# A change to a kernel

A Trainium2 kernel in Tile for eight cores. Each change is traced through the code before it is run; then its result is given, and at the end why.

## The inputs

From the reference program:

~~~python
kernel_name = 'mk_adaln_d1_jaxref_r8_7c7725'
~~~

The reference program's inputs, by name, type and shape, before any split over the cores:

~~~text
L0_attn_x: bfloat16 [8, 256, 256]
L0_attn_W_qkv: bfloat16 [8192, 256]
L0_attn_W_z: bfloat16 [4096, 256]
L0_attn_W_b: bfloat16 [32, 256]
L0_attn_W_a: bfloat16 [32, 256]
L0_attn_conv_w: bfloat16 [8192, 1, 4]
L0_attn_dt_bias: bfloat16 [32]
L0_attn_A_log: bfloat16 [32]
L0_attn_norm_w: bfloat16 [128]
L0_attn_W_out: bfloat16 [256, 4096]
L0_ffn_gate_w: bfloat16 [16, 256]
L0_ffn_W1: bfloat16 [16, 176, 256]
L0_ffn_W2: bfloat16 [16, 256, 176]
L0_ffn_W3: bfloat16 [16, 176, 256]
L0_ffn_Ws1: bfloat16 [352, 256]
L0_ffn_Ws2: bfloat16 [256, 352]
L0_ffn_Ws3: bfloat16 [352, 256]
L0_c: bfloat16 [8, 256]
L0_wmod: bfloat16 [256, 1536]
~~~

## The kernel

This version passes the check below.

~~~python
import concourse.bass as bass
import concourse.tile as tile
from concourse import mybir
from concourse.kernels.custom_comms.mesh import tile_mesh_allgather_device, tile_mesh_alltoall_device
BF = mybir.dt.bfloat16
F32 = mybir.dt.float32
ALU = mybir.AluOpType
ACT = mybir.ActivationFunctionType
ALL = ("core_a", "core_b", "hbm")
GROUPS = [list(range(8))]
P = 128
NB = 8
BLK = 396
VTB = 10
def input_shard_spec():
    return {
        "L0_attn_x": (ALL, None, None),
        "L0_attn_W_z": (ALL, None),
        "L0_attn_W_b": (ALL, None),
        "L0_attn_W_a": (ALL, None),
        "L0_attn_dt_bias": (ALL,),
        "L0_attn_A_log": (ALL,),
        "L0_attn_W_out": (None, ALL),
        "L0_ffn_W1": (ALL, None, None),
        "L0_ffn_W2": (ALL, None, None),
        "L0_ffn_W3": (ALL, None, None),
        "L0_ffn_Ws1": (ALL, None),
        "L0_ffn_Ws2": (None, ALL),
        "L0_ffn_Ws3": (ALL, None),
        "L0_c": (ALL, None),
    }
def kernel(tc, ins, outs):
    nc = tc.nc
    out = outs[0]
    V, S, G, PE, SY = nc.vector, nc.scalar, nc.gpsimd, nc.tensor, nc.sync
    pid = SY.partition_id()
    import contextlib
    with contextlib.ExitStack() as st:
        cp = st.enter_context(tc.tile_pool(name="const", bufs=1))
        wp = st.enter_context(tc.tile_pool(name="wts", bufs=1))
        big = st.enter_context(tc.tile_pool(name="big", bufs=1))
        wk = st.enter_context(tc.tile_pool(name="work", bufs=2))
        sm = st.enter_context(tc.tile_pool(name="small", bufs=4))
        ps = st.enter_context(tc.psum_pool(name="ps", bufs=1))
        dr = st.enter_context(tc.tile_pool(name="dr", bufs=1, space=bass.MemoryType.DRAM))
        prep_cm = tc.tile_pool(name="prep", bufs=1)
        pp_ = prep_cm.__enter__()
        def pst(shape, dt, tag, bufs):
            return ps.tile(shape, dt, tag=tag, bufs=bufs, name="ps_" + tag)
        def psA(dt=F32, n=512):
            return pst([P, n], dt, "A", 3)
        def psB(dt=F32, n=512):
            return pst([P, n], dt, "B", 4)
        def psC(dt=F32, n=512):
            return pst([P, n], dt, "C", 1)
        def bc(ap, n):
            return ap.unsqueeze(len(ap.shape)).to_broadcast([*ap.shape, n])
        def tt(eng, o, a, b, op):
            return eng.tensor_tensor(out=o, in0=a, in1=b, op=op)
        cT = cp.tile([P, 2], BF, name="cT")
        S.dma_start(out=cT[:], in_=ins["L0_c"][0].rearrange("(k p) -> p k", p=P))
        wmod = pp_.tile([P, 2, 1536], BF, name="wmod")
        wmv = ins["L0_wmod"].rearrange("(k p) n -> p k n", p=P)
        S.dma_start(out=wmod[:, :, 0:512], in_=wmv[:, :, 0:512])
        x_sb = cp.tile([P, 2, 256], BF, name="x_sb")
        SY.dma_start(out=x_sb[:], in_=ins["L0_attn_x"][0].rearrange("(k p) d -> p k d", p=P))
        zw = sm.tile([P, 1], F32, name="zw", bufs=1)
        V.memset(zw[:], 0.0)
        S.activation(out=zw[:], in_=zw[:], func=ACT.Tanh)
        wqn = pp_.tile([P, 8, 256], BF, name="wqn")
        cwn = cp.tile([P, 8, 4], BF, name="cwn")
        Wq = ins["L0_attn_W_qkv"]
        Cw = ins["L0_attn_conv_w"]
        for base, n, m in ((2048, 256, 2), (0, 256, 0), (4096, 512, 4)):
            k = n // P
            SY.dma_start(out=wqn[:, m : m + k, :], in_=Wq[bass.ds(pid * n + base, n), :].rearrange("(m p) h -> p m h", p=P))
            SY.dma_start(out=cwn[:, m : m + k, :], in_=Cw[bass.ds(pid * n + base, n), :, :].rearrange("(m p) o j -> p m (o j)", p=P))
        nab = pp_.tile([24, 256], BF, name="nab")
        SY.dma_start(out=nab[0:4, :], in_=ins["L0_attn_W_b"][:, :])
        SY.dma_start(out=nab[4:8, :], in_=ins["L0_attn_W_a"][:, :])
        SY.dma_start(out=nab[8:24, :], in_=ins["L0_ffn_gate_w"][:, :])
        bias8 = cp.tile([P, 8], BF, name="bias8")
        V.memset(bias8[:], 0.0)
        SY.dma_start(out=bias8[:, 4:8], in_=ins["L0_attn_dt_bias"][:].unsqueeze(0).to_broadcast([P, 4]))
        alog = cp.tile([P, 4], BF, name="alog")
        SY.dma_start(out=alog[:], in_=ins["L0_attn_A_log"][:].unsqueeze(0).to_broadcast([P, 4]))
        nw = cp.tile([P, 1], BF, name="nw")
        SY.dma_start(out=nw[:], in_=ins["L0_attn_norm_w"][:].unsqueeze(1))
        wzn = pp_.tile([P, 4, 256], BF, name="wzn")
        SY.dma_start(out=wzn[:], in_=ins["L0_attn_W_z"].rearrange("(m p) h -> p m h", p=P))
        won = pp_.tile([P, 2, 512], BF, name="won")
        SY.dma_start(out=won[:], in_=ins["L0_attn_W_out"].rearrange("(m p) h -> p m h", p=P))
        SY.dma_start(out=wmod[:, :, 512:1536], in_=wmv[:, :, 512:1536])
        w13n = []
        for wname, sname in (("L0_ffn_W1", "L0_ffn_Ws1"), ("L0_ffn_W3", "L0_ffn_Ws3")):
            t = pp_.tile([P, 4, 256], BF, name="n" + wname)
            w = ins[wname].rearrange("e i d -> (e i) d")
            s = ins[sname]
            SY.dma_start(out=t[:, 0:2, :], in_=w[0:256, :].rearrange("(m p) d -> p m d", p=P))
            SY.dma_start(out=t[0:96, 2, :], in_=w[256:352, :])
            SY.dma_start(out=t[96:128, 2, :], in_=s[0:32, :])
            SY.dma_start(out=t[0:12, 3, :], in_=s[32:44, :])
            w13n.append(t)
        w2n = pp_.tile([P, 2, BLK], BF, name="w2n")
        for e in range(2):
            SY.dma_start(out=w2n[:, :, 176 * e : 176 * e + 176], in_=ins["L0_ffn_W2"][e].rearrange("(k p) i -> p k i", p=P))
        SY.dma_start(out=w2n[:, :, 352:396], in_=ins["L0_ffn_Ws2"].rearrange("(k p) i -> p k i", p=P))
        idf = cp.tile([P, P], F32, name="idf")
        G.memset(idf[:], 1.0)
        G.affine_select(out=idf[:], in_=idf[:], pattern=[[-1, P]], compare_op=ALU.is_equal, fill=0.0, base=0, channel_multiplier=1)
        ident = cp.tile([P, P], BF, name="ident")
        V.tensor_copy(out=ident[:], in_=idf[:])
        triu = cp.tile([P, P], F32, name="triu")
        G.memset(triu[:], 1.0)
        G.affine_select(out=triu[:], in_=triu[:], pattern=[[1, P]], compare_op=ALU.is_ge, fill=0.0, base=0, channel_multiplier=-1)
        mneg = cp.tile([P, P], BF, name="mneg")
        V.tensor_scalar(out=mneg[:], in0=triu[:], scalar1=-1.0, scalar2=1e30, op0=ALU.add, op1=ALU.mult)
        selid = cp.tile([P, 32], BF, name="selid")
        tt(V, selid[:], ident[:, 0:32], ident[:, 32:64], ALU.add)
        tt(V, selid[:], selid[:], ident[:, 64:96], ALU.add)
        ones1 = cp.tile([P, 1], BF, name="ones1")
        V.memset(ones1[:], 1.0)
        cneg = cp.tile([P, 32], F32, name="cneg")
        V.memset(cneg[:], -0.5)
        cpos = cp.tile([P, 32], F32, name="cpos")
        V.memset(cpos[:], 0.5)
        th_c = sm.tile([P, 2], F32, name="th_c")
        S.activation(out=th_c[:], in_=cT[:], func=ACT.Tanh, scale=0.5)
        sc_c = sm.tile([P, 2], F32, name="sc_c")
        V.scalar_tensor_tensor(out=sc_c[:], in0=th_c[:], scalar=1.0, in1=cT[:], op0=ALU.add, op1=ALU.mult)
        csil = cp.tile([P, 2, 2, P], BF, name="csil")
        V.tensor_scalar(out=csil[:, 0], in0=bc(sc_c[:], P), scalar1=0.5, scalar2=None, op0=ALU.mult)
        V.scalar_tensor_tensor(out=csil[:, 1], in0=bc(sc_c[:], P), scalar=0.5, in1=csil[:, 0], op0=ALU.mult, op1=ALU.subtract)
        modB = cp.tile([P, 4, 256], F32, name="modB")
        def modmm(i):
            pm = psA()
            for k in range(4):
                PE.matmul(pm[:], lhsT=csil[:, k // 2, k % 2, :], rhs=wmod[:, k % 2, 512 * i : 512 * i + 512], start=k == 0, stop=k == 3)
            return pm
        def modpart(i):
            pm = modmm(i)
            S.copy(out=modB[:, 2 * i - 2 : 2 * i, :].rearrange("p a b -> p (a b)"), in_=pm[:])
        def plus1(i):
            V.tensor_scalar_add(out=modB[:, i, :], in0=modB[:, i, :], scalar1=1.0)
        def gatesign(i):
            sg = sm.tile([P, 256], F32, name="f256", bufs=4)
            V.tensor_scalar(out=sg[:], in0=modB[:, i, :], scalar1=0.0, scalar2=2.0, op0=ALU.is_ge, op1=ALU.mult)
            ab = sm.tile([P, 256], F32, name="f256", bufs=4)
            V.scalar_tensor_tensor(out=ab[:], in0=modB[:, i, :], scalar=-1.0, in1=modB[:, i, :], op0=ALU.mult, op1=ALU.max)
            V.tensor_scalar(out=modB[:, i, :], in0=ab[:], scalar1=0.25, scalar2=None, op0=ALU.max)
            V.scalar_tensor_tensor(out=modB[:, i, :], in0=sg[:], scalar=-1.0, in1=modB[:, i, :], op0=ALU.add, op1=ALU.mult)
        def ln_stats(src):
            st6 = sm.tile([P, 6], F32, name="st6")
            V.bn_stats(out=st6[:], in_=src)
            mv = sm.tile([P, 2], F32, name="mv")
            V.bn_aggr(out=mv[:], in_=st6[:])
            ve = sm.tile([P, 1], F32, name="ve")
            V.tensor_scalar_add(out=ve[:], in0=mv[:, 1:2], scalar1=1e-5)
            rs = sm.tile([P, 1], F32, name="rs")
            tt(G, rs[:], ve[:], cneg[:, 0:1], ALU.pow)
            return mv, rs
        def ln_norm(src, mv, rs):
            t1 = sm.tile([P, 256], F32, name="f256", bufs=4)
            V.tensor_scalar(out=t1[:], in0=src, scalar1=mv[:, 0:1], scalar2=rs[:], op0=ALU.subtract, op1=ALU.mult)
            return t1
        xn = [ln_norm(x_sb[:, k, :], *ln_stats(x_sb[:, k, :])) for k in range(2)]
        pm0 = modmm(0)
        hT = cp.tile([P, 2, 260], BF, name="hT")
        V.memset(hT[:, :, 0:4], 0.0)
        for k in range(2):
            t2 = sm.tile([P, 256], F32, name="f256", bufs=4)
            V.scalar_tensor_tensor(out=t2[:], in0=pm0[:, 256:512], scalar=1.0, in1=xn[k][:], op0=ALU.add, op1=ALU.mult)
            hb = sm.tile([P, 256], BF, name="hb", bufs=2)
            tt(V, hb[:], pm0[:, 0:256], t2[:], ALU.add)
            pt = psC(BF, 256)
            for d in range(2):
                PE.transpose(pt[:, P * d : P * d + P], hb[:, P * d : P * d + P], ident[:])
            hcp = V.tensor_copy(out=hT[:, :, 4 + P * k : 4 + P * k + P], in_=pt[:].rearrange("p (d t) -> p d t", d=2))
        hA = big.tile([P, NB, 520], BF, name="hA")
        tile_mesh_allgather_device(tc, hA[:], hT[:].rearrange("p d t -> p (d t)"), "R p f -> S p R f", replica_groups=GROUPS)
        hAv = hA[:].rearrange("p b (d t) -> p b d t", d=2)
        WTs = [wp.tile([P, 2, 4, 512], BF, name=f"WT{i}", tag=f"WT{i}") for i in range(2)]
        def wt(d, j, m):
            return WTs[m // 4][:, d, j, P * (m % 4) : P * (m % 4) + P]
        DG = {}
        def dgprep(m):
            DG[m] = pp_.tile([P, 4, P], BF, name="dg", bufs=6)
            tt(G, DG[m][:], ident[:].unsqueeze(1).to_broadcast([P, 4, P]), bc(cwn[:, m, :], P), ALU.mult)
        def wtprep(m):
            dg = DG[m]
            for d in range(2):
                pw = psB()
                PE.matmul(pw[:], lhsT=wqn[:, m, P * d : P * d + P], rhs=dg[:].rearrange("p a b -> p (a b)"), start=True, stop=True)
                o = WTs[m // 4][:, d, :, P * (m % 4) : P * (m % 4) + P]
                i_ = pw[:].rearrange("p (j c) -> p j c", j=4)
                if d and m in (2, 3):
                    V.tensor_copy(out=o, in_=i_)
                else:
                    S.copy(out=o, in_=i_)
        with tc.issue_after(hcp.ins):
            for m in (2, 3):
                dgprep(m)
                wtprep(m)
            for m in (0, 1, 4, 5, 6, 7):
                dgprep(m)
        L = {}
        Es = [big.tile([P, 32, 130], BF, name=f"E{c}", tag=f"E{c}") for c in range(2)]
        with tc.issue_after(hcp.ins):
            for c in range(2):
                G.memset(Es[c][:, :, 0:1], 0.0)
            for n in ("T32d", "T32t"):
                L[n, 0] = L[n, 1] = big.tile([P, 32, P], BF, name=n)
                G.memset(L[n, 0][:], 0.0)
        wab = wp.tile([P, 2, 24], BF, name="wab")
        pt = psC(BF, 48)
        for d in range(2):
            PE.transpose(pt[:, 24 * d : 24 * d + 24], nab[:, P * d : P * d + P], ident[0:24, 0:24])
        V.tensor_copy(out=wab[:], in_=pt[:].rearrange("p (d c) -> p d c", d=2))
        def weave(*lists):
            items = []
            for li, l in enumerate(lists):
                for i, f in enumerate(l):
                    items.append(((i + 0.5) / len(l), li, f))
            items.sort(key=lambda t: (t[0], t[1]))
            for _, _, f in items:
                f()
        def skew(n, stages):
            steps = []
            last = max(d for d, _ in stages)
            for t in range(n + last):
                for d, fn in sorted(stages, key=lambda s: -s[0]):
                    if 0 <= t - d < n:
                        steps.append(lambda fn=fn, b=t - d: fn(b))
            return steps
        expA = cp.tile([P, 4], F32, name="expA")
        xab = cp.tile([P, 16, 8], F32, name="xab")
        xabs = cp.tile([P, 16, 8], F32, name="xabs")
        l1 = cp.tile([P, 16, 8], F32, name="l1")
        lnb = cp.tile([P, 16, 4], F32, name="lnb")
        ld = cp.tile([P, 16, 4], F32, name="ld")
        gh = cp.tile([P, 2, 2, 32], F32, name="gh")
        sc2 = cp.tile([P, 2, 32], F32, name="sc2")
        gm = cp.tile([P, 32], F32, name="gm")
        rows = cp.tile([P, 2, 2, 3, 32], BF, name="rows")
        r1 = cp.tile([P, 2, 2, 32], F32, name="r1")
        gT = cp.tile([96, 2, 2, P], BF, name="gT")
        def gate_logits():
            S.activation(out=expA[:], in_=alog[:], func=ACT.Exp)
            pab = psC(F32, 128)
            for c in range(2):
                for b in range(NB):
                    i = (c * 8 + b) * 8
                    for d in range(2):
                        PE.matmul(pab[:, i : i + 8], lhsT=hAv[:, b, d, 4 + P * c : 4 + P * c + P], rhs=wab[:, d, 0:8], start=d == 0, stop=d == 1)
            tt(V, xab[:], pab[:].rearrange("p (i j) -> p i j", j=8), bias8[:].unsqueeze(1).to_broadcast([P, 16, 8]), ALU.add)
            S.activation(out=xabs[:], in_=xab[:], func=ACT.Abs)
            S.activation(out=xabs[:], in_=xabs[:], func=ACT.Exp, scale=-1.0)
            S.activation(out=l1[:], in_=xabs[:], func=ACT.Ln, bias=1.0)
            V.scalar_tensor_tensor(out=lnb[:], in0=xab[:, :, 0:4], scalar=0.0, in1=l1[:, :, 0:4], op0=ALU.min, op1=ALU.subtract)
            V.scalar_tensor_tensor(out=ld[:], in0=xab[:, :, 4:8], scalar=0.0, in1=l1[:, :, 4:8], op0=ALU.max, op1=ALU.add)
            V.scalar_tensor_tensor(out=ld[:], in0=ld[:], scalar=-1.0, in1=expA[:].unsqueeze(1).to_broadcast([P, 16, 4]), op0=ALU.mult, op1=ALU.mult)
        def gate_cumsum():
            pg = psC(F32, 64)
            PE.matmul(pg[:], lhsT=triu[:], rhs=ld[:].rearrange("p i j -> p (i j)"), start=True, stop=True)
            ldv = ld[:].rearrange("p (c b) j -> p c (b j)", c=2)
            lnbv = lnb[:].rearrange("p (c b) j -> p c (b j)", c=2)
            V.tensor_copy(out=gh[:, :, 0, :], in_=pg[:].rearrange("p (c u) -> p c u", c=2))
            tt(V, gh[:, :, 1, :], lnbv, gh[:, :, 0, :], ALU.subtract)
            tt(V, gm[:], gh[:, 1, 0, :], ldv[:, 1, :], ALU.subtract)
            S.activation(out=sc2[:, 0, :], in_=gm[:], func=ACT.Exp)
            S.activation(out=sc2[:, 1, :], in_=gh[:, 1, 0, :], func=ACT.Exp)
            V.tensor_copy(out=rows[:, :, :, 0, :], in_=gh[:])
            tt(V, r1[:], gh[:], rows[:, :, :, 0, :], ALU.subtract)
            V.tensor_copy(out=rows[:, :, :, 1, :], in_=r1[:])
            tt(V, r1[:], r1[:], rows[:, :, :, 1, :], ALU.subtract)
            V.tensor_copy(out=rows[:, :, :, 2, :], in_=r1[:])
            V.tensor_scalar(out=sc2[:], in0=sc2[:], scalar1=-1.0, scalar2=None, op0=ALU.mult)
        def gate_rows():
            pt = psC(BF, 512)
            for c in range(2):
                for w in range(2):
                    i = (c * 2 + w) * P
                    PE.transpose(pt[0:96, i : i + P], rows[:, c, w, :, :].rearrange("p a b -> p (a b)"), ident[:])
            V.tensor_copy(out=gT[:], in_=pt[0:96, :].rearrange("p (c w t) -> p c w t", c=2, w=2))
        WzT = wp.tile([P, 2, 512], BF, name="WzT")
        WoT = wp.tile([P, 4, 256], BF, name="WoT")
        nwf = cp.tile([P, 1], F32, name="nwf")
        WX = 4 * BLK + 1024
        wx = dr.tile([NB, P, WX], BF, name="wx")
        w2l = big.tile([96, 256], BF, name="w2l")
        def expert_prep():
            wxm = pp_.tile([P, WX], BF, name="wxm")
            G.memset(wxm[:, 4 * BLK + 768 :], 0.0)
            for w in range(2):
                for d in range(2):
                    pt = psA(BF, 512)
                    for k in range(4):
                        r = P if k < 3 else 12
                        PE.transpose(pt[:, P * k : P * k + r], w13n[w][0:r, k, P * d : P * d + P], ident[0:r, 0:r])
                    o = (2 * w + d) * BLK
                    S.copy(out=wxm[:, o : o + BLK], in_=pt[:, 0:BLK])
            for k in range(4):
                r = P if k < 3 else 12
                pt = psA(BF, 256)
                for d in range(2):
                    PE.transpose(pt[0:r, P * d : P * d + P], w2n[:, d, P * k : P * k + r], ident[:])
                o = 4 * BLK + 256 * k
                S.copy(out=wxm[0:r, o : o + 256], in_=pt[0:r, :])
            tile_mesh_allgather_device(tc, wx[:], wxm[:], "R p f -> S R p f", replica_groups=GROUPS)
            SY.dma_start(out=w2l[:], in_=wx[:, 0:12, 4 * BLK + 768 :])
        def proj_prep():
            for i in (1, 2):
                modpart(i)
            for d in range(2):
                pt = psA(BF, 512)
                for m in range(4):
                    PE.transpose(pt[:, P * m : P * m + P], wzn[:, m, P * d : P * d + P], ident[:])
                S.copy(out=WzT[:, d, :], in_=pt[:])
            G.tensor_scalar(out=nwf[:], in0=nw[:], scalar1=11.313708498984761, scalar2=None, op0=ALU.mult)
            for d in range(2):
                pt = psA(BF, 512)
                for m in range(4):
                    PE.transpose(pt[:, P * m : P * m + P], won[:, d, P * m : P * m + P], ident[:])
                S.activation(out=WoT[:, :, P * d : P * d + P], in_=pt[:].rearrange("p (m c) -> p m c", m=4), func=ACT.Copy, scale=nwf[:])
        def open_late():
            prep_cm.__exit__(None, None, None)
            late_ = st.enter_context(tc.tile_pool(name="late", bufs=1, reuse_waits="tile"))
            L["late"] = late_
            L["Kw"] = late_.tile([P, 32, P], BF, name="Kw")
            L["Sst"] = late_.tile([P, 32, P], BF, name="Sst")
        class Ph:
            pass
        PH = []
        for c in range(2):
            ph = Ph()
            ph.c, ph.off, ph.E = c, 4 + P * c, Es[c]
            ph.Vt = [None] * NB
            PH.append(ph)
        def decay(ph, b):
            c = ph.c
            pe = psB()
            PE.matmul(pe[:], lhsT=ident[:], rhs=mneg[:].unsqueeze(1).to_broadcast([P, 4, P]), start=True, stop=False)
            for j in range(4):
                u = 4 * b + j
                o = pe[:, P * j : P * j + P]
                PE.matmul(o, lhsT=selid[0:96, u : u + 1].to_broadcast([96, P]), rhs=gT[:, c, 0, :], start=False, stop=False)
                PE.matmul(o, lhsT=gT[:, c, 1, :], rhs=selid[0:96, u : u + 1].to_broadcast([96, P]), start=False, stop=j == 3)
            S.activation(out=ph.E[:, 4 * b : 4 * b + 4, 1:129], in_=pe[:].rearrange("p (j t) -> p j t", j=4), func=ACT.Exp)
        FIRST = {}
        def qk_steps(ph):
            off = ph.off
            ph.n2 = sm.tile([P, 8, 2], F32, name="n2", bufs=2)
            ph.ninv = sm.tile([P, 8, 2], F32, name="ninv", bufs=2)
            ph.inv = sm.tile([P, 8, 2], F32, name="inv", bufs=2)
            ph.nn = sm.tile([P, 8, 2], F32, name="nn_", bufs=2)
            ph.ks, ph.qs = [None, None], [None, None]
            pns = {}
            def proj(bh, kh, w):
                lst = (ph.ks, ph.qs)[w]
                if lst[bh] is None:
                    lst[bh] = big.tile([P, 2, 512], BF, name="kq"[w] + "T", bufs=4 - w)
                    if w == 0:
                        pns[bh] = psC(F32, 8)
                m = 2 + kh if w == 0 else kh
                pp = psA()
                for j in range(4):
                    for d in range(2):
                        mm = PE.matmul(
                            pp[:], lhsT=wt(d, j, m),
                            rhs=hAv[:, 4 * bh : 4 * bh + 4, d, off - 3 + j : off - 3 + j + P],
                            start=j == 0 and d == 0, stop=j == 3 and d == 1,
                        )
                FIRST.setdefault("k", mm)
                if w == 0:
                    S.copy(out=lst[bh][:, kh, :], in_=pp[:])
                    ksq = wk.tile([P, 512], BF, name="ksq", bufs=2)
                    if ph.c:
                        S.activation(out=ksq[:], in_=lst[bh][:, kh, :], func=ACT.Square)
                    else:
                        tt(V, ksq[:], lst[bh][:, kh, :], lst[bh][:, kh, :], ALU.mult)
                    for b in range(4):
                        PE.matmul(pns[bh][:, 2 * b + kh : 2 * b + kh + 1], lhsT=ksq[:, P * b : P * b + P], rhs=ones1[:], start=True, stop=True)
                else:
                    S.activation(out=lst[bh][:, kh, :], in_=pp[:], func=ACT.Copy, scale=-1.0)
            def norms(bh):
                sl = slice(4 * bh, 4 * bh + 4)
                V.tensor_scalar(out=ph.n2[:, sl, :], in0=pns[bh][:].rearrange("p (b k) -> p b k", k=2), scalar1=1e-24, scalar2=None, op0=ALU.max)
                V.reciprocal(out=ph.inv[:, sl, :], in_=ph.n2[:, sl, :])
                V.tensor_scalar(out=ph.ninv[:, sl, :], in0=ph.inv[:, sl, :], scalar1=-1.0, scalar2=None, op0=ALU.mult)
                tt(G, ph.nn[:, sl, :], ph.n2[:, sl, :], cpos[:, 0:8].rearrange("p (b k) -> p b k", k=2), ALU.pow)
            ksteps, qsteps = [], []
            for bh in range(2):
                for kh in range(2):
                    ksteps.append(lambda bh=bh, kh=kh: proj(bh, kh, 0))
                    qsteps.append(lambda bh=bh, kh=kh: proj(bh, kh, 1))
                ksteps.append(lambda bh=bh: norms(bh))
            return ksteps, qsteps
        def kq_alloc(ph):
            ph.AT = big.tile([P, 32, P], BF, name=f"AT{ph.c}", tag=f"AT{ph.c}")
            ph.el = big.tile([P, 32], BF, name="el", bufs=2)
        def gram(ph, b, w):
            k_, r_ = ph.ks[b // 4], (ph.ks, ph.qs)[w][b // 4]
            q = slice(P * (b % 4), P * (b % 4) + P)
            pk = psC(F32, 256) if ph.c and w else psB(F32, 256)
            for kh in range(2):
                PE.matmul(pk[:, P * kh : P * kh + P], lhsT=k_[:, kh, q], rhs=r_[:, kh, q], start=True, stop=True)
            KQ = wk.tile([P, 2, P], BF, name="KQ", bufs=3)
            if (ph.c, w) != (1, 0):
                tt(V, KQ[:], pk[:].rearrange("p (k t) -> p k t", k=2), bc(ph.ninv[:, b, :], P), ALU.mult)
                return KQ
            for kh in range(2):
                S.activation(out=KQ[:, kh], in_=pk[:, P * kh : P * kh + P], func=ACT.Copy, scale=ph.ninv[:, b, kh : kh + 1])
            return KQ
        def kkmat(ph, b):
            KQ = gram(ph, b, 0)
            us = slice(4 * b, 4 * b + 4)
            tt(G if ph.c else V, ph.AT[:, us, :].rearrange("p (k q) t -> p k q t", k=2), KQ[:].unsqueeze(2).to_broadcast([P, 2, 2, P]), ph.E[:, us, 0:P].rearrange("p (k q) t -> p k q t", k=2), ALU.mult)
            if ph.c == 0:
                V.tensor_copy(out=ph.el[:, us], in_=ph.E[:, us, 128])
        def kqmat(ph, b):
            KQ = gram(ph, b, 1)
            p_o = ph.E[:, 4 * b : 4 * b + 4, 1 : P + 1].rearrange("p (k q) t -> p k q t", k=2)
            tt(G, p_o, KQ[:].unsqueeze(2).to_broadcast([P, 2, 2, P]), p_o, ALU.mult)
        def elim_steps(ph):
            AT = ph.AT
            s = {}
            X = V
            def ext(r):
                if r == 0:
                    s["Ad"] = big.tile([P, 32, 32], BF, name="Ad", tag=f"y{ph.c}")
                    s["AU"] = big.tile([P, 32, 32], BF, name="AU", bufs=2)
                q = slice(32 * r, 32 * r + 32)
                V.tensor_copy(out=s["Ad"][q, :, :], in_=AT[q, :, q])
                G.memset(AT[q, :, q], 0.0)
            def turn():
                V.transpose(out=s["AU"][:], in_=s["Ad"][:].rearrange("p u t -> p t u"))
                s["TU"] = big.tile([P, 32, 32], F32, name="TU", tag=f"y{ph.c}")
                s["tmp"] = big.tile([P, 256], F32, name="elim", bufs=2)
                s["TB"] = s["AU"]
            def init():
                X.tensor_copy(out=s["TU"][:], in_=s["AU"][:])
            def colsplit(j, h):
                n = 31 - j
                w = (j + 1 - h) // 2
                if w == 0:
                    return None
                cs = slice(h, j, 2)
                return n, w, cs, s["tmp"][:, 128 * h : 128 * h + n * w].rearrange("p (n w) -> p n w", n=n)
            def mulh(j, h):
                if (a := colsplit(j, h)) is not None:
                    n, w, cs, t = a
                    tt(V, t, bc(s["AU"][:, j + 1 :, j], w), s["TU"][:, j, cs].unsqueeze(1).to_broadcast([P, n, w]), ALU.mult)
            def addh(j, h):
                if (a := colsplit(j, h)) is not None:
                    n, w, cs, t = a
                    tt(V, s["TU"][:, j + 1 :, cs], s["TU"][:, j + 1 :, cs], t, ALU.add)
            def mul(j):
                n, w = 31 - j, j
                tt(X, s["tmp"][:, 0 : n * w].rearrange("p (n w) -> p n w", n=n), bc(s["AU"][:, j + 1 :, j], w), s["TU"][:, j, 0:w].unsqueeze(1).to_broadcast([P, n, w]), ALU.mult)
            def add(j):
                n, w = 31 - j, j
                tt(X, s["TU"][:, j + 1 :, 0:w], s["TU"][:, j + 1 :, 0:w], s["tmp"][:, 0 : n * w].rearrange("p (n w) -> p n w", n=n), ALU.add)
            def fin():
                TB = s["TB"]
                X.tensor_copy(out=TB[:], in_=s["TU"][:])
                s["fin"] = X.memset(TB[:].rearrange("p a b -> p (a b)")[:, 0:1024:33], 1.0)
            def back(w):
                if w == 0:
                    s["TC"] = big.tile([P, 2, 32, 32], BF, name="TC", tag=f"y{ph.c}")
                TB, TC = s["TB"], s["TC"]
                if w == 0:
                    V.transpose(out=TC[:, 0].rearrange("p u c -> p c u"), in_=TB[:].rearrange("p t c -> p c t"))
                else:
                    V.transpose(out=TC[:, 1].rearrange("p u t -> p t u"), in_=TB[:])
                T = L["T32d" if w == 0 else "T32t", ph.c]
                for r in range(4):
                    q = slice(32 * r, 32 * r + 32)
                    if w == 0:
                        V.tensor_copy(out=T[q, :, q], in_=TC[q, w])
                    else:
                        s["bk"] = V.tensor_copy(out=T[q, :, q], in_=TC[q, w])
            steps = [lambda r=r: ext(r) for r in range(4)] + [turn, init]
            for j in range(1, 31):
                steps += [lambda j=j, h=h, f=f: f(j, h) for f in (mulh, addh) for h in range(2)]
            steps += [fin]
            return steps, [lambda w=w: back(w) for w in range(2)], s
        def vproj(ph, b):
            pv = psA()
            for j in range(4):
                for d in range(2):
                    PE.matmul(pv[:], lhsT=hAv[:, b, d, ph.off - 3 + j : ph.off - 3 + j + P], rhs=WTs[1][:, d, j, :], start=j == 0 and d == 0, stop=j == 3 and d == 1)
            if ph.c == 0:
                if b % 4 == 0:
                    ph.vw = wk.tile([P, 4, 4, P], BF, name="vw", tag="wb", bufs=2)
                Vt = ph.vw[:, b % 4]
            else:
                Vt = L["late"].tile([P, 4, P], BF, name="Vt", bufs=8)[:]
            ph.Vt[b] = Vt
            for kh in range(2):
                if ph.c and kh:
                    V.tensor_scalar(out=Vt[:, 2 * kh : 2 * kh + 2, :].rearrange("p q t -> p (q t)"), in0=pv[:, 256 * kh : 256 * kh + 256], scalar1=ph.nn[:, b, kh : kh + 1], scalar2=None, op0=ALU.mult)
                    continue
                S.activation(out=Vt[:, 2 * kh : 2 * kh + 2, :].rearrange("p q t -> p (q t)"), in_=pv[:, 256 * kh : 256 * kh + 256], func=ACT.Copy, scale=ph.nn[:, b, kh : kh + 1])
        def kwmat(ph, b):
            if b % 2:
                return
            iel = sm.tile([P, 8], F32, name="iel", bufs=2)
            tt(V, iel[:].rearrange("p (i q) -> p i q", q=2), ph.el[:, 4 * b : 4 * b + 8].rearrange("p (i q) -> p i q", q=2), bc(ph.inv[:, b : b + 2, :].rearrange("p b k -> p (b k)"), 2), ALU.mult)
            pt = psA(BF, 512)
            for i in range(4):
                q = (b + i // 2) % 4
                PE.transpose(pt[:, P * i : P * i + P], ph.ks[b // 4][:, i % 2, P * q : P * q + P], ident[:])
            kr = wk.tile([P, 512], BF, name="kr")
            S.copy(out=kr[:], in_=pt[:])
            for i in range(2):
                tt(G, L["Kw"][:, 4 * b + 4 * i : 4 * b + 4 * i + 4, :].rearrange("p (k q) d -> p k q d", k=2), kr[:, 256 * i : 256 * i + 256].rearrange("p (k d) -> p k d", k=2).unsqueeze(2).to_broadcast([P, 2, 2, P]), bc(iel[:, 4 * i : 4 * i + 4].rearrange("p (k q) -> p k q", k=2), P), ALU.mult)
        def attn_steps(ph):
            c, E, AT = ph.c, ph.E, ph.AT
            Sst = L["Sst"]
            T32d, T32t = L["T32d", c], L["T32t", c]
            T = {}
            def four(b, fn, pre=None, chain=False):
                p4 = psA() if chain and c == 1 and b > 3 else psB()
                if pre is not None:
                    PE.matmul(p4[:], lhsT=ident[:], rhs=pre, start=True, stop=False)
                for j in range(4):
                    u = 4 * b + j
                    o = p4[:, P * j : P * j + P]
                    prs = fn(j, u)
                    for i, (l, r) in enumerate(prs):
                        mm = PE.matmul(o, lhsT=l, rhs=r, start=pre is None and i == 0, stop=(i == len(prs) - 1) and (pre is None or j == 3))
                FIRST.setdefault("chain", mm)
                return p4
            def evac(eng, name, p4, add=None, bufs=2):
                t = wk.tile([P, 4, P], BF, name=name, bufs=bufs)
                fl = t[:].rearrange("p a b -> p (a b)")
                if add is not None:
                    tt(V, fl, p4[:], add.rearrange("p a b -> p (a b)"), ALU.add)
                elif eng is S:
                    S.copy(out=fl, in_=p4[:])
                else:
                    V.tensor_copy(out=fl, in_=p4[:])
                return t
            def s0(b):
                T["NN", b] = evac(S, "NN", four(b, lambda j, u: [(AT[:, u, :], T32d[:, u, :])], chain=True))
                T["NNT", b] = evac(V if c and b < 4 else S, "NNT", four(b, lambda j, u: [(T32d[:, u, :], AT[:, u, :])], chain=True))
            def s1(b):
                NN, NNT = T["NN", b], T["NNT", b]
                us = slice(4 * b, 4 * b + 4)
                T["N2", b] = evac(S, "N2", four(b, lambda j, u: [(NNT[:, j, :], NN[:, j, :])]))
                T["M1", b] = evac(V, "M1", four(b, lambda j, u: [(NN[:, j, :], T32t[:, u, :])]), add=T32t[:, us, :])
            def s2(b):
                N2, M1 = T["N2", b], T["M1", b]
                p4 = four(b, lambda j, u: [(N2[:, j, :], M1[:, j, :])])
                T["TT", b] = AT[:, 4 * b : 4 * b + 4, :]
                tt(V, T["TT", b].rearrange("p a b -> p (a b)"), p4[:], M1[:].rearrange("p a b -> p (a b)"), ALU.add)
            def s2q(b):
                T["tq", b] = []
                for kh in range(2):
                    pq = psA() if kh else psB()
                    for w in range(2):
                        PE.matmul(pq[:, 256 * w : 256 * w + 256], lhsT=(ph.ks, ph.qs)[w][b // 4][:, kh, P * (b % 4) : P * (b % 4) + P], rhs=Sst[:, 4 * b + 2 * kh : 4 * b + 2 * kh + 2, :], start=True, stop=True)
                    tq = wk.tile([P, 2, 2, P], BF, name="tq", bufs=4)
                    tt(V, tq[:], pq[:].rearrange("p (w q t) -> p w q t", w=2, q=2), bc(sc2[:, :, 4 * b + 2 * kh : 4 * b + 2 * kh + 2], P), ALU.mult)
                    T["tq", b].append(tq)
            def s2z(b):
                pz = psC() if c == 1 and 2 <= b < 6 else psA()
                for d in range(2):
                    PE.matmul(pz[:], lhsT=hAv[:, b, d, ph.off : ph.off + P], rhs=WzT[:, d, :], start=d == 0, stop=d == 1)
                sz = wk.tile([P, 512], BF, name="sz", bufs=3)
                S.activation(out=sz[:], in_=pz[:], func=ACT.Silu)
                T["sz", b] = sz
            def s3(b):
                TT = T["TT", b]
                us = slice(4 * b, 4 * b + 4)
                Vt = ph.Vt[b]
                if c == 1:
                    tq = T["tq", b]
                    pd = four(b, lambda j, u: [(TT[:, j, :], Vt[:, j, :]), (TT[:, j, :], tq[j // 2][:, 0, j % 2, :])])
                else:
                    pd = four(b, lambda j, u: [(TT[:, j, :], Vt[:, j, :])])
                T["dl", b] = evac(V if c == 0 and b >= 5 else S, "dl", pd)
            def s4(b):
                us = slice(4 * b, 4 * b + 4)
                dl = T["dl", b]
                if c == 0:
                    po = four(b, lambda j, u: [(E[:, u, 1 : P + 1], dl[:, j, :])])
                else:
                    tq = T["tq", b]
                    po = four(b, lambda j, u: [(E[:, u, 1 : P + 1], dl[:, j, :]), (ident[:], tq[j // 2][:, 1, j % 2, :])])
                ssq = sm.tile([P, 4], F32, name="ssq")
                for j in range(4):
                    junk = wk.tile([P, P], BF, name="junk", bufs=2)
                    S.activation(out=junk[:], in_=po[:, P * j : P * j + P], func=ACT.Square, accum_out=ssq[:, j : j + 1])
                og = wk.tile([P, 4, P], BF, name="og", bufs=3)
                tt(V, og[:].rearrange("p a b -> p (a b)"), po[:], T["sz", b][:], ALU.mult)
                T["og", b] = og
                rr = sm.tile([P, 4], F32, name="rr")
                G.tensor_scalar(out=rr[:], in0=ssq[:], scalar1=128e-6, scalar2=None, op0=ALU.add)
                rp = sm.tile([P, 4], F32, name="rp")
                tt(G, rp[:], rr[:], cneg[:, 0:4], ALU.pow)
                dg = wk.tile([P, 4, P], BF, name="dgr", bufs=3)
                tt(G, dg[:], ident[:].unsqueeze(1).to_broadcast([P, 4, P]), bc(rp[:], P), ALU.mult)
                T["dg", b] = dg
                if c == 0:
                    pS = four(b, lambda j, u: [(L["Kw"][:, u, :], dl[:, j, :])])
                    if b >= 4:
                        V.tensor_copy(out=Sst[:, us, :].rearrange("p a b -> p (a b)"), in_=pS[:])
                    else:
                        S.copy(out=Sst[:, us, :].rearrange("p a b -> p (a b)"), in_=pS[:])
            def s5(b):
                og, dg = T["og", b], T["dg", b]
                T["ogT", b] = evac(S, "ogT", four(b, lambda j, u: [(og[:, j, :], dg[:, j, :])]))
            def s6(b):
                ogT = T["ogT", b]
                if b == 0:
                    ph.ysend = big.tile([P, NB, 256], BF, name="ysend", tag="y0")
                py = psA(F32, 256)
                for j in range(4):
                    PE.matmul(py[:], lhsT=ogT[:, j, :], rhs=WoT[:, j, :], start=j == 0, stop=j == 3)
                S.copy(out=ph.ysend[:, b, :], in_=py[:])
            return s0, s1, s2, s3, s4, s5, s6, s2z, s2q
        def a2a(ph):
            ph.yrecv = big.tile([P, NB, 256], BF, name="yrecv", tag="y1")
            tile_mesh_alltoall_device(tc, ph.yrecv[:], ph.ysend[:], replica_groups=GROUPS)
        def ffn_steps(ph, wts=None):
            c = ph.c
            f = {}
            psX = psB if wts else psA
            def head():
                py = psA(F32, 256)
                for r in range(NB):
                    PE.matmul(py[:], lhsT=ident[:], rhs=ph.yrecv[:, r, :], start=r == 0, stop=r == NB - 1)
                x1 = sm.tile([P, 256], F32, name="x1", bufs=2)
                f["x1"] = x1
                tt(V, x1[:], py[:], modB[:, 0, :], ALU.mult)
                tt(V, x1[:], x1[:], x_sb[:, c, :], ALU.add)
                f["st"] = ln_stats(x1[:])
            def headb():
                x1 = f["x1"]
                mv, rs = f["st"]
                t1 = sm.tile([P, 256], F32, name="f256", bufs=4)
                V.scalar_tensor_tensor(out=t1[:], in0=x1[:], scalar=mv[:, 0:1], in1=modB[:, 2, :], op0=ALU.subtract, op1=ALU.mult)
                h2 = sm.tile([P, 2, 256], BF, name="h2", bufs=1)
                V.scalar_tensor_tensor(out=h2[:, 0, :], in0=t1[:], scalar=rs[:], in1=modB[:, 1, :], op0=ALU.mult, op1=ALU.add)
                h2f = sm.tile([P, 256], F32, name="f256", bufs=4)
                V.scalar_tensor_tensor(out=h2f[:], in0=t1[:], scalar=rs[:], in1=modB[:, 1, :], op0=ALU.mult, op1=ALU.add)
                tt(V, h2[:, 1, :], h2f[:], h2[:, 0, :], ALU.subtract)
                f["h2"] = h2
            def head2():
                h2 = f["h2"]
                h2T = sm.tile([P, 4, P], BF, name="h2T", bufs=1)
                for w in range(2):
                    pt = psA(BF, 256)
                    for d in range(2):
                        PE.transpose(pt[:, P * d : P * d + P], h2[:, w, P * d : P * d + P], ident[:])
                    o = h2T[:, 2 * w : 2 * w + 2, :].rearrange("p a b -> p (a b)")
                    if w and c == 0:
                        V.tensor_copy(out=o, in_=pt[:])
                    else:
                        S.copy(out=o, in_=pt[:])
                f["h2T"] = h2T
            def route():
                h2T = f["h2T"]
                pl = psB(F32, 16)
                for d in range(4):
                    PE.matmul(pl[:], lhsT=h2T[:, d, :], rhs=wab[:, d % 2, 8:24], start=d == 0, stop=d == 3)
                sc = sm.tile([P, 16], F32, name="sc", bufs=2)
                S.activation(out=sc[:], in_=pl[:], func=ACT.Tanh, scale=0.5)
                V.tensor_scalar(out=sc[:], in0=sc[:], scalar1=0.5, scalar2=0.5, op0=ALU.mult, op1=ALU.add)
                gs = sm.tile([P, 8], F32, name="gs", bufs=2)
                V.memset(gs[:], -1.0)
                V.tensor_reduce(out=gs[:, 0:4], in_=sc[:].rearrange("p (g e) -> p g e", g=4), axis=mybir.AxisListType.X, op=ALU.max)
                g8 = sm.tile([P, 8], F32, name="g8", bufs=2)
                V.max(out=g8[:], in_=gs[:])
                mk = sm.tile([P, 16], F32, name="mk", bufs=2)
                V.scalar_tensor_tensor(out=mk[:].rearrange("p (g e) -> p g e", g=4), in0=bc(gs[:, 0:4], 4), scalar=g8[:, 1:2], in1=sc[:].rearrange("p (g e) -> p g e", g=4), op0=ALU.is_ge, op1=ALU.mult)
                t8 = sm.tile([P, 8], F32, name="t8", bufs=2)
                V.max(out=t8[:], in_=mk[:])
                cw_ = sm.tile([P, 16], F32, name="cw_", bufs=2)
                V.scalar_tensor_tensor(out=cw_[:], in0=mk[:], scalar=t8[:, 3:4], in1=sc[:], op0=ALU.is_ge, op1=ALU.mult)
                ws = sm.tile([P, 1], F32, name="ws", bufs=2)
                V.tensor_reduce(out=ws[:], in_=cw_[:], axis=mybir.AxisListType.X, op=ALU.add)
                wr = sm.tile([P, 1], F32, name="wr", bufs=2)
                V.reciprocal(out=wr[:], in_=ws[:])
                comb = sm.tile([P, 16], F32, name="comb", bufs=2)
                V.tensor_scalar(out=comb[:], in0=cw_[:], scalar1=wr[:], scalar2=None, op0=ALU.mult)
                f["comb"] = comb
                f["glo"] = sm.tile([P, NB, 12], BF, name="glo", bufs=2)
            def yalloc():
                f["yo"] = psC(F32, 256)
            def load(r):
                if wts is not None:
                    return
                wb = wk.tile([P, 4 * BLK + 768], BF, name="wb", tag="wb", bufs=2)
                SY.dma_start(out=wb[:], in_=wx[r, :, 0 : 4 * BLK + 768])
                f["wb", r] = wb[:, 0 : 4 * BLK].rearrange("p (w d i) -> p w d i", w=2, d=2)
                f["wb2", r] = wb[:, 4 * BLK :].rearrange("p (k n) -> p k n", k=3)
            def f0(r):
                h2T, comb = f["h2T"], f["comb"]
                wb = wts[0][r] if wts else f["wb", r]
                gt = wk.tile([P, BLK], BF, name="gt")
                p1 = psA(F32, BLK)
                p3 = psX(F32, BLK)
                for w, pp in ((0, p1), (1, p3)):
                    for d in range(2):
                        PE.matmul(pp[:], lhsT=h2T[:, d, :], rhs=wb[:, w, d, :], start=d == 0, stop=d == 1)
                sl_ = wk.tile([P, BLK], BF, name="msl", bufs=2)
                S.activation(out=sl_[:], in_=p1[:], func=ACT.Silu)
                for a, z, s_ in ((0, 176, comb[:, 2 * r : 2 * r + 1]), (176, 352, comb[:, 2 * r + 1 : 2 * r + 2])):
                    V.scalar_tensor_tensor(out=gt[:, a:z], in0=p3[:, a:z], scalar=s_, in1=sl_[:, a:z], op0=ALU.mult, op1=ALU.mult)
                tt(V, gt[:, 352:396], p3[:, 352:396], sl_[:, 352:396], ALU.mult)
                V.tensor_copy(out=f["glo"][:, r, :], in_=gt[:, 384:396])
                f["gt", r] = gt
            def f1(r):
                gt = f["gt", r]
                pt = psX(BF, 384)
                for k in range(3):
                    PE.transpose(pt[:, P * k : P * k + P], gt[:, P * k : P * k + P], ident[:])
                gT_ = wk.tile([P, 3, P], BF, name="mgT")
                S.copy(out=gT_[:].rearrange("p a b -> p (a b)"), in_=pt[:])
                f["gT", r] = gT_
            def f2(r):
                gT_ = f["gT", r]
                wb2 = wts[1][r] if wts else f["wb2", r]
                for k in range(3):
                    PE.matmul(f["yo"][:], lhsT=gT_[:, k, :], rhs=wb2[:, k, :], start=r == 0 and k == 0, stop=False)
            def tail():
                yo, x1 = f["yo"], f["x1"]
                pt = psA(BF, 128)
                PE.transpose(pt[0:96, :], f["glo"][:].rearrange("p r i -> p (r i)"), ident[:])
                gl = sm.tile([96, P], BF, name="gl", bufs=2)
                S.copy(out=gl[:], in_=pt[0:96, :])
                PE.matmul(yo[:], lhsT=gl[:], rhs=w2l[:], start=False, stop=True)
                ob = sm.tile([P, 256], F32, name="f256", bufs=4)
                tt(V, ob[:], yo[:], modB[:, 3, :], ALU.mult)
                om = big.tile([P, 256], BF, name=f"om{c}")
                tt(V, om[:], ob[:], x1[:], ALU.add)
                ph.om = om
            def send():
                om = ph.om
                oa = L["late"].tile([P, NB, 256], BF, name="oa")
                tile_mesh_allgather_device(tc, oa[:], om[:], "R p f -> S p R f", replica_groups=GROUPS)
                SY.dma_start(out=out[:, P * c : P * c + P, :].rearrange("b t d -> t b d"), in_=oa[:])
            return (head, headb, head2, route, yalloc, f0, f1, f2, tail), send
        p0, p1_ = PH
        k0, q0 = qk_steps(p0)
        k1, q1 = qk_steps(p1_)
        gate_logits()
        gate_cumsum()
        gate_rows()
        for f in k0:
            f()
        kq_alloc(p0)
        for b in range(NB):
            decay(p0, b)
            kkmat(p0, b)
        el0, back0, sx = elim_steps(p0)
        for f in el0[:6]:
            f()
        el0 = el0[6:]
        kq_alloc(p1_)
        W = {m: (lambda m=m: wtprep(m)) for m in (0, 1, 4, 5, 6, 7)}
        kks = [[f for b in range(4 * h, 4 * h + 4) for f in (lambda b=b: decay(p1_, b), lambda b=b: kkmat(p1_, b))] for h in range(2)]
        with tc.manual_schedule(engines={mybir.EngineType.DVE}):
            weave(el0[:20], [k1[0], k1[1], W[0]])
            k1[2]()
            weave(el0[20:64], [W[1], k1[3], W[4], W[5], k1[4], W[6], W[7]])
            k1[5]()
            weave(el0[64:], [q0[0]] + kks[0] + [q0[1], expert_prep] + kks[1] + [proj_prep, q0[2], q0[3]])
            for f in back0:
                f()
        open_late()
        el1, back1, _ = elim_steps(p1_)
        A0, A1 = attn_steps(p0), attn_steps(p1_)
        wts = ([None] * 8, [None] * 8)
        def hold(pool, name, width, r13, r2):
            t = pool.tile([P, 32, width], BF, name=name + "w", tag=name)
            fl = t[:].rearrange("p a b -> p (a b)")
            o = 0
            for r in r13:
                wts[0][r] = fl[:, o : o + 4 * BLK].rearrange("p (w d i) -> p w d i", w=2, d=2)
                SY.dma_start(out=fl[:, o : o + 4 * BLK], in_=wx[r, :, 0 : 4 * BLK])
                o += 4 * BLK
            for r in r2:
                wts[1][r] = fl[:, o : o + 768].rearrange("p (k n) -> p k n", k=3)
                SY.dma_start(out=fl[:, o : o + 768], in_=wx[r, :, 4 * BLK : 4 * BLK + 768])
                o += 768
        kq1 = [lambda b=b: kqmat(p1_, b) for b in range(NB)]
        v1 = [lambda b=b: vproj(p1_, b) for b in range(NB)]
        v0 = [lambda b=b: vproj(p0, b) for b in range(NB)]
        kq0 = [lambda b=b: kqmat(p0, b) for b in range(NB)]
        fills = {
            0: [v0[0], kq0[0], v0[1], lambda: plus1(2), lambda: gatesign(0), lambda: gatesign(3)],
            1: [v0[2], kq0[1], kq0[2], v0[3]],
            2: [v0[4], kq0[3], kq0[4], v0[5]],
            3: [v0[6], kq0[5], kq0[6]],
            4: [v0[7], kq0[7]],
            5: [q1[0]],
            6: [q1[1]],
            7: [q1[2]],
            8: [q1[3], kq1[0], v1[0], kq1[1]],
            9: [v1[1], kq1[2], v1[2], kq1[3]],
            10: [v1[3], kq1[4], v1[4], kq1[5]],
            11: [v1[5], kq1[6], v1[6]],
            12: [v1[7], kq1[7]],
        }
        elim = el1[6:-1]
        (head, headb, head2, route, yalloc, f0, f1, f2, ftail), send0 = ffn_steps(p0, wts)
        f0at = {19: (0,), 20: (1,), 21: (2,)}
        eng = {mybir.EngineType.PE, mybir.EngineType.Activation, mybir.EngineType.DVE}
        with tc.manual_schedule(engines=eng):
            for t in range(24):
                ops = []
                if t == 1:
                    S.activation(out=zw[:], in_=zw[:], func=ACT.Silu)
                for A, base in ((A0, 0), (A1, 9)):
                    s0, s1, s2, s3, s4, s5, s6, s2z, s2q = A
                    for d, fn in ((7, s6), (6, s5), (4, s4), (3, s3), (3, s2z), (2, s2), (2, s2q if base else None), (1, s1), (0, s0)):
                        b = t - base - d
                        if fn is not None and 0 <= b < NB:
                            ops.append(lambda fn=fn, b=b: fn(b))
                nf = [lambda r=r: f0(r) for r in f0at.get(t, ())]
                nf += [lambda r=r: f2(r) for r in f0at.get(t - 2, ())]
                nf += [lambda r=r: f1(r) for r in f0at.get(t - 1, ())]
                if t < 4:
                    ops.append(lambda: kwmat(p0, 2 * t))
                if t == 0:
                    with tc.issue_after(sx["bk"].ins):
                        for f in el1[:6]:
                            f()
                ops2 = list(fills.get(t, ()))
                if t > 18:
                    ops2 = nf
                if t <= 7:
                    n = -(-len(elim) // (8 - t))
                    ex = elim[:n]
                    del elim[:n]
                    weave(ops, ops2, ex)
                else:
                    weave(ops, ops2)
                if t == 7:
                    el1[-1]()
                    back1[0]()
                if t == 8:
                    back1[1]()
                if t == 14:
                    a2a(p0)
                    hold(big, "AT0", P, (0, 1), (0,))
                    hold(big, "E0", 130, (2, 3), (1,))
                    hold(wp, "WT0", P, (4, 5), (2,))
                    hold(wp, "WT1", P, (6, 7), (3,))
                if t == 15:
                    head()
                if t == 16:
                    headb()
                if t == 17:
                    head2()
                if t == 18:
                    route()
                    yalloc()
                if t == 20:
                    hold(big, "AT1", P, (), (4, 5, 6, 7))
            a2a(p1_)
            (hd, hdb, hd2, rt, ya, g0, g1, g2, gtail), send1 = ffn_steps(p1_, wts)
            f0(3), f0(4), f1(3), f0(5), f1(4), f2(3)
            hd()
            f0(6), f1(5), f2(4)
            hdb()
            f0(7), f1(6), f2(5)
            hd2()
            rt()
            f1(7)
            g0(0)
            f2(6), f2(7)
            g0(1)
            ftail()
            ya()
            send0()
            g1(0)
            for r in range(2, NB + 2):
                for d, g in ((0, g0), (1, g1), (2, g2)):
                    if 0 <= r - d < NB:
                        g(r - d)
            gtail()
        send1()
~~~

## The check

Each version is built for the chip and then run in the instruction-level simulator with its race detector on. The run must end, and the outputs must be finite and agree with the reference within bounds. A version can fail by a data race, a semaphore race, a deadlock, NaN or inf, wrong values, a read of memory that it has not written, or a refusal by the build. The simulator fills memory that was never written with NaN and refuses most reads of bytes that still belong to an earlier tile. Tile gives a tile its slot at its first write; tiles of one tag take their slots in the order in which the code first writes them, while other ready work may be reordered; a deadlock over slots is found when the kernel is built.

## Change 1, to the kernel above

~~~diff
--- before.py
+++ after.py
@@ -600,7 +600,7 @@
                 rp = sm.tile([P, 4], F32, name="rp")
                 tt(G, rp[:], rr[:], cneg[:, 0:4], ALU.pow)
                 dg = wk.tile([P, 4, P], BF, name="dgr", bufs=3)
-                tt(G, dg[:], ident[:].unsqueeze(1).to_broadcast([P, 4, P]), bc(rp[:], P), ALU.mult)
+                tt(V if c and b > 5 else G, dg[:], ident[:].unsqueeze(1).to_broadcast([P, 4, P]), bc(rp[:], P), ALU.mult)
                 T["dg", b] = dg
                 if c == 0:
                     pS = four(b, lambda j, u: [(L["Kw"][:, u, :], dl[:, j, :])])
@@ -865,15 +865,17 @@
             (hd, hdb, hd2, rt, ya, g0, g1, g2, gtail), send1 = ffn_steps(p1_, wts)
             f0(3), f0(4), f1(3), f0(5), f1(4), f2(3)
             hd()
-            f0(6), f1(5), f2(4)
+            f1(5), f2(4)
             hdb()
-            f0(7), f1(6), f2(5)
+            f0(6)
             hd2()
+            f1(6), f2(5)
             rt()
-            f1(7)
+            f0(7)
             g0(0)
-            f2(6), f2(7)
+            f1(7), f2(6)
             g0(1)
+            f2(7)
             ftail()
             ya()
             send0()
~~~

### Trace

1. Diff, in order.
 - Hunk 1, in `s4`: the `dg` product (tag `dgr`, 3 slots, SBUF) goes to `V` for `c == 1`, `b` 6 and 7. It reads `ident` and `rp` and writes `dg`.
 - Hunk 2, the tail: `f0(6)` moves after `hdb()`; `f1(6), f2(5)` move after `hd2()`; `f0(7)` moves after `rt()`; `f1(7)` moves after `g0(0)`, ahead of `f2(6)`; `f2(7)` moves after `g0(1)`. Tags touched include `gt` (2), `mgT` (2), `msl` (2), `h2T` (1), PSUM A (3), B (4), C (1).

2. Hunk 1 operands. `ident` is bf16 [128,128] broadcast to [128,4,128], `rp` is fp32 [128,4] broadcast along the last dim, and the output is bf16 in SBUF. The Trainium skill lists `tensor_tensor` as an ordinary VectorE operation, and every operand starts at partition 0, so the two-input quadrant hazard does not arise. All are legal.

3. Hunk 1 order. Does V, held in code order, wait on something behind it? `rp` comes from G after `rr`, which needs `ssq` from the S squares of `po`. `po` needs `dl` (S evacuation for c=1) and `tq` (V, earlier). The `og` product on V precedes and needs only `po` and `sz`. The `dgr` slot for b=6 was last used by b=3, read by `s5(3)` at t=18, while `s4(6)` runs at t=19. Nothing points forward, so this closes.

4. `gt`, 2 slots, first writes in new order: 3, 4, 5, 6, 7, g0, g1, g2. `f0(5)` takes gt3's slot, read by `f1(3)` before it. `f0(6)` takes gt4's, read by `f1(4)` before. `f0(7)` takes gt5's, read by `f1(5)` before `hdb()`. `g0(0)` takes gt6's, read by `f1(6)` before `rt()`. `g0(1)` takes gt7's; `f1(7)` stands just before it. `g0(2)` takes the slot of `g0(0)`, released by `g1(0)`. Each reader precedes the reuse.

5. `mgT`, 2 slots: 3, 4, 5, 6, 7, g1(0). `f1(5)` follows `f2(3)`; `f1(6)` follows `f2(4)`; `f1(7)` follows `f2(5)`; `g1(0)` follows `f2(6)`; `g1(1)` follows `f2(7)`. No forward wait here either.

6. PSUM C: `yo` for p0 is accumulated by `f2(r)` through `f2(7)` and closed by `ftail()`'s `stop=True`; `ya()` comes after. `f2(7)` still precedes `ftail()`. The accumulation starts at r=0 with k=0, earlier, at t=21. Order is kept.

7. `h2T`: `h2T = sm.tile([P, 4, P], BF, name="h2T", bufs=1)` in `head2`. Both `ffn_steps` calls use the same pool and name, so one slot serves p0's and p1's tile. Who reads p0's tile? `route` (t=18) and every `f0(r)`: `PE.matmul(pp[:], lhsT=h2T[:, d, :], ...)`. Before the change, `f0(7)` preceded `hd2()`, so `route` and all eight `f0` readers came before p1's first write. Now `f0(6)` still precedes `hd2()`, but `f0(7)` follows both `hd2()` and `rt()`.

8. Does that only move work, or does it close a ring? Follow it in code order. `hd2()` with c=1: PE transposes into `pt`, then `S.copy(out=o, in_=pt[:])` makes the first write to p1's `h2T`. That write needs the single slot, freed only after p0's tile has been read for the last time, in `f0(7)`'s four matmuls. PE order is `hd2` transposes, `f1(6)`, `f2(5)`, `rt`'s `PE.matmul(pl[:], lhsT=h2T[:, d, :], ...)`, then `f0(7)`'s matmuls. `rt`'s matmul reads p1's `h2T`, so it waits for the S copy. The S copy waits for `f0(7)`, which sits behind `rt` on PE.

9. Can the scheduler pull `f0(7)` forward? The tail lies inside `with tc.manual_schedule(engines=eng)`, and `eng` holds PE, Activation and DVE. Those three are thereby held to code order. S also meets the ring alone: `hd2`'s copies precede `f1(6)`'s copy and `f0(7)`'s Silu on its queue. No other engine issues `f0(7)`'s matmuls.

10. Could the second slot of some other tag rescue it? `f["h2T"]` is per closure, so `f0(7)` names p0's tile, not p1's; p0's release cannot come earlier. `h2` is also one slot: p0's is read only by `head2` at t=17, before `hdb()`, so that tag closes.

11. Weighing. The `dg` move, `gt`, `mgT` and `yo` hold. The `h2T` ring, write waits on `f0(7)`, `f0(7)` waits behind `rt`, `rt` waits on the write, holds on every run and needs no timing. The expected failure is a slot deadlock found at the build.

Verdict before the run: it deadlocks (chance of passing: 4 in 100).

### Result

The version deadlocked.

~~~text
concourse.bass_interp.DeadlockException: Deadlock detected!
Tile h2T_3420 (needed by I-3424, InstTensorCopy from kernel.py::661) is waiting for a slot of tag 'h2T' (without tag= or offset=, a tile's tag is its name) of pool 'small' (bufs=1); all of that tag's slots are held by h2T_3006.
If the tiles on a line above must be live at the same time, raise bufs= for their tag or give some of them another tag.
Core 0, ins I-3428, InstTensorCopy from kernel.py::661 deadlocked waiting for instruction I-3424, InstTensorCopy from kernel.py::661 to start in instruction I-3428
Core 0, ins I-3434, InstTensorCopy from kernel.py::721 deadlocked waiting for instruction I-3428, InstTensorCopy from kernel.py::661 to start in instruction I-3434
Core 0, ins I-3439, InstMatmult from kernel.py::667 deadlocked waiting for instruction I-3424, InstTensorCopy from kernel.py::661 to complete in instruction I-3439
Core 0, ins I-3440, InstMatmult from kernel.py::667 deadlocked waiting for instruction I-3424, InstTensorCopy from kernel.py::661 to complete in instruction I-3440
Core 0, ins I-3440, InstMatmult from kernel.py::667 deadlocked waiting for instruction I-3439, InstMatmult from kernel.py::667 to start in instruction I-3440
Core 0, ins I-3441, InstMatmult from kernel.py::667 deadlocked waiting for instruction I-3440, InstMatmult from kernel.py::667 to start in instruction I-3441
Core 0, ins I-3444, InstActivation from kernel.py::669 deadlocked waiting for instruction I-
~~~

## Trying a fix

Steps 7 to 9 found it: `h2T_3420`, wanted by copy I-3424 (line 661), waits for `h2T_3006`. The route matmuls I-3439 to I-3441 (line 667) wait ahead of the moved `f0(7)`. The message is cut. `f0(7)` must precede `hd2()`; this needs no second slot.

~~~diff
--- before.py
+++ after.py
@@ -868,9 +868,8 @@
             f1(5), f2(4)
             hdb()
-            f0(6)
+            f0(6), f0(7)
             hd2()
             f1(6), f2(5)
             rt()
-            f0(7)
             g0(0)
             f1(7), f2(6)
~~~

All eight `f0` readers of the old `h2T` now stand before its rewrite, so the ring opens. The `gt` slot of `f0(7)` was read by `f1(5)`, and that of `g0(0)` by `f1(6)`. `mgT`, `msl` and the PSUM tags also find earlier readers, and no allocation grows. A second fault that the deadlock hid, perhaps around the moved `dg` product, is the remaining and small risk. Chance of passing: 93 in 100.

The patched version passed the check.

The patched version passed, so with `f0(7)` ahead of `hd2()` the build finds an order and the simulated outputs agree; it was not run on a chip. The patch removes the ring. The sentence in the try that `f0(7)` must precede `hd2()` is too strict. The copies of `hd2()` run on Activation, and its transposes on PE do not wait for them, so by the code `f0(7)` need only stand before `rt()` on PE. A place between `f2(5)` and `rt()` closes no ring either, but no run tested it. It gives up one part of the change, `f0(7)` between `rt()` and `g0(0)`. The other moves and the `dg` product on `V` stay; no run tested either alone.

## Why change 1 failed

A tile that shares a one-slot tag can be written only after the last reader of the tile before it. Where the engines are held to code order, that reader must not stand behind an instruction that waits for the new write. Both halves take their `h2T` from one pool under one name, with `bufs=1`. In the original kernel `f0(7)` stood before `hd2()`, so one slot sufficed.

On a chip. The build stops while the instructions are being ordered, so no program exists and nothing reaches a chip.

The trace in hindsight. The forecast was right. Steps 7 and 8 decided it, and step 9 gave the fixed order that keeps `f0(7)` from being pulled forward. Step 9 also says "S also meets the ring alone", and that is false: the copy in `hd2()` waits for the matmuls of `f0(7)` on PE, not for its Silu, so the order on Activation alone closes no ring. The slot accounts in steps 4 and 5 recount correctly: `f1(7)` precedes `g0(1)`, and `f1(5)` follows `f2(3)`. The patched version keeps the `dg` product on `V` and the moved calls except the place of `f0(7)`, and its pass agrees with steps 3 and 6. Step 10 is wrong that p0's `h2` is read only by `head2`: `headb` reads `h2[:, 0, :]` at t=16 too, which also comes before `hdb()`, so its conclusion about that tag stands.

To carry over. When calls are moved inside a manually ordered block, check for each single-slot tile that no reader of it stands, on its own engine, behind the next tile's first write or behind an instruction that waits for that write, directly or through other engines.
